# A change to a kernel

A Trainium2 kernel in raw Bass. Each change is traced through the code before it is run; then its result is given, and at the end why.

## The inputs

The reference program's inputs, by name, type and shape:

~~~text
x: float32 [4, 256, 256]
ctx_512: float32 [4, 256, 64]
g_xattn: float32 [2]
g_ffn: float32 [2]
L0_xattn_W_k: float32 [64, 64]
L0_xattn_b_k: float32 [64]
L0_xattn_ln_gamma: float32 [256]
L0_xattn_ln_beta: float32 [256]
L0_ffn_router_w: float32 [8, 256]
L0_ffn_gate_w: float32 [8, 688, 256]
L0_ffn_up_w: float32 [8, 688, 256]
L0_ffn_down_w: float32 [8, 256, 688]
L1_xattn_W: float32 [1, 128]
L1_xattn_b: float32 [1]
L1_ffn_gate_w: float32 [15, 256]
L1_ffn_w1: float32 [15, 176, 256]
L1_ffn_w2: float32 [15, 256, 176]
L1_ffn_w3: float32 [15, 176, 256]
L1_ffn_sw1: float32 [176, 256]
L1_ffn_sw2: float32 [256, 176]
L1_ffn_sw3: float32 [176, 256]
~~~

## The kernel

This version passes the check below. Parts that the changes do not touch are left out, as marked.

~~~python
import concourse.bass as bass
from concourse import mybir
from contextlib import ExitStack
P = 128
B, N, H, D = 4, 256, 256, 64
T = B * N
NT = T // P
KH = H // P
E0, F0 = 8, 688
E1, F1 = 15, 176
SHARED = 0
def most_tiles(experts):
    return min(experts * (T // P), (2 * T + (P - 1) * experts) // P)
S0, S1 = most_tiles(E0), most_tiles(E1)
KF0 = [(j, min(P, F0 - j * P)) for j in range(-(-F0 // P))]
KF1 = [(j, min(P, F1 - j * P)) for j in range(-(-F1 // P))]
CH0 = F0 // 2
GU0, GU1 = KH * 2 * F0, KH * 2 * F1
WD0, WD1 = len(KF0) * H, len(KF1) * H
GUALL = E0 * GU0
WDALL = E0 * WD0
def second_weights():
    had_gu = had_dn = 0
    for k in range(1, E0):
        gu, dn = min(E1 + 1, k * GU0 // GU1), min(E1 + 1, k * WD0 // WD1)
        if gu > had_gu or dn > had_dn:
            yield k, had_gu, gu, had_dn, dn
        had_gu, had_dn = gu, dn
C_ID = 0
C_DESC = C_ID + P
C_THR = C_DESC + 16
C_LT = C_THR + NT
C_SLOT = C_LT + E1 * E1
C_NH = C_SLOT + S1
C_VAL = C_NH + 1
C_PAD = C_VAL + 4 * NT
C_ALL = C_PAD + S1
H_TRI, H_ONE, H_LO, H_ALL = 0, P, 2 * P, 3 * P
EARLY = 3
RING = 4
M_CTX = 0
M_WK = M_CTX + T
M_WJ = M_WK + D
M_WI = M_WJ + P
M_ALL = M_WI + 1
M_ROWS = 80
V_GAMMA, V_BETA, V_GX, V_GF = 0, N, 2 * N, 2 * N + 2
V_ALL = 2 * N + 4
LN_EPS = 1e-5
SIM_EPS = 1e-6
SIM_SCALE = float(N) ** -0.5
NEVER = -3.0e38
def build(nc, x, small, vecs, router, const_f, const_h, gu0, wd0a, wd0b, gu1, wd1a, wd1b, out):
    fp32, fp16, i32 = mybir.dt.float32, mybir.dt.float16, mybir.dt.int32
    ALU = mybir.AluOpType
    ACT = mybir.ActivationFunctionType
    X = mybir.AxisListType.X
    rows = nc.dram_tensor("rows", (T, H), fp32).ap()
    results = nc.dram_tensor("results", (2 * T + S1 * P, H), fp32).ap()
# ... lines 60 to 64 left out
    with ctx:
        def sb(name, shape, dt=fp32):
            return ctx.enter_context(nc.sbuf_tensor(name, shape, dt))
        def sem(name):
            return ctx.enter_context(nc.semaphore(name))
        wgu = sb("wgu", [P, GUALL])
        wdn = sb("wdn", [P, WDALL])
        xs = sb("xs", [P, NT, H])
        xn = sb("xn", [P, NT, H])
        edge = sb("edge", [P, NT, H])
        small_sb = sb("small_sb", [M_ROWS, M_ALL])
        vec_sb = sb("vec_sb", [P, V_ALL])
# ... lines 77 to 84 left out
        kv = sb("kv", [P, NT, D])
        half_si = sb("half_si", [P, NT])
        half_b = sb("half_b", [P, NT])
        pT = sb("pT", [P, 2, H])
        oT = lower[0:D, T:2 * T].rearrange("p (i n) -> p i n", n=P)
        z = sb("z", [P, 4, N])
        e = sb("e", [P, 2, N])
        st = sb("st", [P, NT, 6])
        mv = sb("mv", [P, NT, 2])
        ve = sb("ve", [P, NT])
        rs = sb("rs", [P, NT])
        mx = sb("mx", [P, NT])
        nmx = sb("nmx", [P, NT])
        sm = sb("sm", [P, NT])
        rc = sb("rc", [P, NT])
        cc = sb("cc", [P, NT])
        x_in = sb("x_in", [P, RING, H])
        xT = sb("xT", [P, 2, H])
        th = sb("th", [P, F0])
        hh = sb("hh", [P, F0])
        hT = sb("hT", [P, len(KF0) * P])
        y_sb = sb("y_sb", [P, RING, H])
        lo1 = z[:].bitcast(fp16).rearrange("p a b -> p (a b)").rearrange("p (i n) -> p i n", n=P)
        hi1 = pT[:].bitcast(fp16).rearrange("p a b -> p (a b)")[:, 0:2 * NT * S1].rearrange("p (i s) -> p i s", s=S1)
        hi2 = e[:].bitcast(fp16).rearrange("p a b -> p (a b)")[:, 0:4 * NT * S1].rearrange(
            "p (i q s) -> p i q s", q=2, s=S1)
        val16 = sb("val16", [P, 2 * NT, 2], fp16)
        gu_copy = y_sb[:].rearrange("p r h -> p (r h)")[:, 0:4 * F1].rearrange("p (r f) -> p r f", f=2 * F1)
        free = (E1 + 1) * GU1
        y_got = wgu[:, free:free + 2 * NT * H].rearrange("p (i k h) -> p i k h", k=2, h=H)
        xnT = wgu[:, free + 2 * NT * H:free + 3 * NT * H].rearrange("p (i h) -> p i h", h=H)
        psum = [ctx.enter_context(nc.psum_tensor(f"bank{i}", [P, 512], fp32)) for i in range(8)]
        ident = cf[:, C_ID:C_ID + P]
        x_here = [sem(f"x_here{i}") for i in range(B)]
        small_here, vec_here, router_here = sem("small_here"), sem("vec_here"), sem("router_here")
        const_here, constb_here = sem("const_here"), sem("constb_here")
        w0_here = [sem(f"w0_here{i}") for i in range(E0)]
        w1_here = [sem(f"w1_here{i}") for i, _ in enumerate(second_weights())]
        out_stored = sem("out_stored")
        kvT_done, kv_done, kvT_copied, kv_copied = sem("kvT_done"), sem("kv_done"), sem("kvT_copied"), sem("kv_copied")
        gates_done = sem("gates_done")
        p_var, p_rstd, p_ready = sem("p_var"), sem("p_rstd"), sem("p_ready")
        pT_done, pT_copied = sem("pT_done"), sem("pT_copied")
        oT_done, oT_copied, sim_done = sem("oT_done"), sem("oT_copied"), sem("sim_done")
        s_var, s_rstd, s_read, z_scaled = sem("s_var"), sem("s_rstd"), sem("s_read"), sem("z_scaled")
        gamma_ready, z_ready, exp_done = sem("gamma_ready"), sem("z_ready"), sem("exp_done")
        dve_step = sem("dve_step")
        pool_step = sem("pool_step")
        x2_var, x2_rstd = sem("x2_var"), sem("x2_rstd")
        mix_ready, mixed = sem("mix_ready"), sem("mixed")
        norm_ready = sem("norm_ready")
        half_shared, gu_copied, z_copied, z_added = (
            sem("half_shared"), sem("gu_copied"), sem("z_copied"), sem("z_added"))
        sj_done, si_done, si_copied, edge_th, edge_c_ready, edge_ready = (
            sem("sj_done"), sem("si_done"), sem("si_copied"), sem("edge_th"), sem("edge_c_ready"), sem("edge_ready"))
        kept, filled = {}, [0]
        LARGEST = {"oh": 2 * NT * E1, "w12": 2 * NT * E1, "A": (NT + 1) * E1, "cmp": E1 * NT,
                   "lt": E1 * E1, "scmp": S1 * (E1 - 1), "place": 2 * NT, "lo": 2 * NT, "hi": 2 * NT, "lof": 2 * NT, "L": NT * E1, "L2": NT * E1, "w": NT * E1, "R2": NT * E1}
        STAY = ("c1", "c2", "tok", "dst", "owner")
        def work(name, *shape, dt=fp32):
            if name not in kept:
                most = LARGEST.get(name, S1)
                if name == "scmp":
# ... lines 148 to 159 left out
                return flat
            if len(shape) == 2:
                return flat.rearrange("p (a b) -> p a b", b=shape[1])
            return flat.rearrange("p (a b c) -> p a b c", b=shape[1], c=shape[2])
        class Mixture:
            def __init__(m, n, experts, tiles, kf, chunk, ahead):
                m.split = 4 if n == 0 else 1
                m.n, m.E, m.S, m.kf, m.ahead = n, experts, tiles, kf, ahead
                m.logits = [psum[6][:, 0:(NT - 2) * experts].rearrange("p (i e) -> p i e", e=experts),
                            psum[2 + n][:, 0:2 * experts].rearrange("p (i e) -> p i e", e=experts)]
                m.ranks = psum[0 if n == 0 else 2][:, 0:(NT + 1) * experts].rearrange("p (i e) -> p i e", e=experts)
                m.inverse = psum[3][:, 0:2 * tiles].rearrange("p (q s) -> p q s", q=2)
                m.var, m.rstd, m.xn_ready = sem(f"var{n}"), sem(f"rstd{n}"), sem(f"xn_ready{n}")
                m.xnT_done, m.xnT_copied = sem(f"xnT_done{n}"), sem(f"xnT_copied{n}")
                m.logits_done, m.picked = sem(f"logits_done{n}"), sem(f"picked{n}")
                m.shifted, m.exps = sem(f"shifted{n}"), sem(f"exps{n}")
                m.ranks_done = sem(f"ranks_done{n}")
                m.onehots_ready, m.inverse_done = sem(f"onehots_ready{n}"), sem(f"inverse_done{n}")
                m.tokens_ready, m.targets_ready = sem(f"tokens_ready{n}"), sem(f"targets_ready{n}")
                m.experts_ready = sem(f"experts_ready{n}")
                m.rows_stored = sem(f"rows_stored{n}")
                m.x_loaded = [sem(f"x_loaded{n}{r}") for r in range(RING)]
                m.xT_done, m.xT_copied = sem(f"xT_done{n}"), sem(f"xT_copied{n}")
                m.gu_done, m.th_done, m.h_made = sem(f"gu_done{n}"), sem(f"th_done{n}"), sem(f"h_made{n}")
                m.hT_done = sem(f"hT_done{n}")
# ... lines 185 to 205 left out
        mix = [Mixture(0, E0, S0, KF0, CH0, 1), Mixture(1, E1, S1, KF1, F1, 2)]
        def steps(eng, step, total, full):
            for s in range(RING):
                step(s, s)
            groups = full // RING
            with eng.Fori(1, groups) as j:
                for r in range(RING):
                    step(j * RING + r, r)
            for s in range(RING * groups, total):
                step(s, s % RING)
        def landed(n, r):
            return n * (16 // RING) + (16 - 16 // RING * r)
        def since(eng, semaphore, value):
            if not isinstance(value, int) or value > 0:
                eng.wait_ge(semaphore, value)
        def below(s, limit):
            return not isinstance(s, int) or s < limit
        SCORES = (3, 4, 5, 7)
        block = ctx.enter_context(nc.Block())
        @block.sync
        def _(sp):
            for b in range(B):
                sp.dma_start(xs[:, 2 * b:2 * b + 2, :], x_t[:, 2 * b:2 * b + 2, :]).then_inc(x_here[b], 16)
            sp.dma_start(router_sb[:], router).then_inc(router_here, 16)
            sp.dma_start(ch[:], const_h).then_inc(constb_here, 16)
# ... lines 231 to 235 left out
            for m in mix:
                for b in range(B):
                    sp.wait_ge(m.xn_ready, 2 * b + 2)
                    sp.dma_start(rows_t[:, 2 * b:2 * b + 2, :], xn[:, 2 * b:2 * b + 2, :]).then_inc(m.rows_stored, 16)
                if m is mix[0]:
                    for n, (k, gu_a, gu_z, dn_a, dn_z) in enumerate(second_weights()):
# ... lines 242 to 258 left out
            for i in range(NT):
                sp.wait_ge(mix[1].x_new, i + 1)
                sp.dma_start(out_t[:, i, :], xs[:, i, :]).then_inc(out_stored, 16)
            sp.wait_ge(out_stored, 16 * NT)
        @block.gpsimd
        def _(pool):
            minus_half = cf[:, C_NH:C_NH + 1].to_broadcast([P, 2])
            pool.wait_ge(const_here, 16)
            def rstd(b, var, ready):
                pool.wait_ge(var, b + 1)
                nc.gpsimd.tensor_tensor(rs[:, 2 * b:2 * b + 2], ve[:, 2 * b:2 * b + 2], minus_half,
                                        ALU.pow).then_inc(ready, 1)
            def scale_z(i):
                pool.wait_ge(s_read, i + 1)
                nc.gpsimd.tensor_tensor(z[:, i % 4, :], z[:, i % 4, :], gamma16[:], ALU.mult).then_inc(z_scaled, 1)
            for b in range(B):
                rstd(b, p_var, p_rstd)
# ... lines 276 to 285 left out
            def gather(m, t):
                nc.gpsimd.indirect_dma_start(
                    out=x_in[:, t % RING, :], out_offset=None, in_=rows,
                    in_offset=bass.IndirectOffsetOnAxis(ap=m.tok[:, t:t + 1], axis=0)).then_inc(m.x_loaded[t % RING], 16)
            def scatter(m, s):
                nc.gpsimd.indirect_dma_start(
                    out=results, out_offset=bass.IndirectOffsetOnAxis(ap=m.dst[:, s:s + 1], axis=0),
                    in_=y_sb[:, s % RING, :], in_offset=None).then_inc(m.y_stored[s % RING], 16)
            def ready_to_gather(m):
                pool.wait_ge(m.tokens_ready, 1)
                pool.wait_ge(m.rows_stored, 16 * B)
# ... lines 297 to 310 left out
            def finish_edge(s):
                if s < RING:
                    for i in range(2 * s, 2 * s + 2):
                        pool.wait_ge(edge_th, i + 1)
                        nc.gpsimd.tensor_scalar(edge[:, i, :], edge[:, i, :], edge_c[:, 0:1], edge_c[:, 0:1],
                                                ALU.mult, ALU.add).then_inc(edge_ready, 1)
# ... lines 317 to 325 left out
            def hidden_shared(i):
                cols = slice(i % 2 * F1, (i % 2 + 1) * F1)
                pool.wait_ge(gu_copied, 2 * i + 2)
                since(pool, m1.hT_done, i - 1)
                nc.gpsimd.tensor_tensor(hh[:, cols], th[:, cols], gu_copy[:, i % 2, 0:F1],
                                        ALU.mult).then_inc(half_shared, 1)
                pool.wait_ge(half_shared, i + 1)
                nc.gpsimd.tensor_tensor(hh[:, cols], hh[:, cols], gu_copy[:, i % 2, F1:2 * F1],
                                        ALU.mult).then_inc(m1.h_made, 1)
            hidden_shared(0)
            hidden_shared(1)
            for i in range(NT):
                if i + 2 < NT:
                    hidden_shared(i + 2)
                pool.wait_ge(z_copied, i + 1)
                nc.gpsimd.tensor_tensor(xs[:, i, :], edge[:, i, :], xs[:, i, :], ALU.add).then_inc(z_added, 1)
                if i >= EARLY:
                    if i == EARLY:
# ... lines 344 to 347 left out
        def _(act):
# ... lines 349 to 351 left out
            act.wait_ge(vec_here, 16)
            nc.scalar.activation(tg[:], vec_sb[:, V_GX:V_GX + 4], ACT.Tanh).then_inc(gates_done, 1)
            act.wait_ge(kv_done, 1)
            nc.scalar.activation(kv[:].rearrange("p i d -> p (i d)"), psum[5][:, :], ACT.Copy).then_inc(kv_copied, 1)
            def copy_keys(h):
                act.wait_ge(kvT_done, h + 1)
                nc.scalar.activation(kvT[:, h * 512:(h + 1) * 512], psum[3 + 3 * h][0:D, :], ACT.Copy).then_inc(kvT_copied, 1)
            def copy_pT(i):
                act.wait_ge(pT_done, i + 1)
                since(act, oT_done, i - 1)
                nc.scalar.activation(pT[:, i % 2, :], psum[i % 2][:, 0:H], ACT.Copy).then_inc(pT_copied, 1)
            def copy_oT(i):
                act.wait_ge(oT_done, i + 1)
                nc.scalar.activation(oT[:, i, :], psum[2][0:D, 0:P], ACT.Copy).then_inc(oT_copied, 1)
            def exps(b):
                for i in (2 * b, 2 * b + 1):
                    act.wait_ge(z_ready, b + 1)
                    nc.scalar.activation(e[:, i % 2, :], z[:, i % 4, :], ACT.Exp, bias=nmx[:, i:i + 1],
                                         accum_out=sm[:, i:i + 1]).then_inc(exp_done, 1)
            def copy_xnT(m, i, dst):
                act.wait_ge(m.xnT_done, i + 1)
                nc.scalar.activation(dst, psum[i % 2][:, 0:H], ACT.Copy).then_inc(m.xnT_copied, 1)
            copy_pT(0)
            copy_pT(1)
            copy_keys(0)
            copy_oT(0)
            copy_pT(2)
            copy_oT(1)
            copy_pT(3)
            copy_oT(2)
            copy_keys(1)
            for i in range(3, NT):
                if i + 1 < NT:
                    copy_pT(i + 1)
                copy_oT(i)
                if i == 5:
                    exps(0)
            act.wait_ge(si_done, 1)
            nc.scalar.activation(half_si[:], psum[2][:, 0:NT], ACT.Copy, scale=0.5).then_inc(si_copied, 1)
            act.wait_ge(si_copied, 1)
            act.wait_ge(sj_done, 2)
            for i in range(NT):
                b = i // 2
                nc.scalar.activation(edge[:, i, :], psum[6 - 6 * (b // 2)][:, (b % 2) * N:(b % 2 + 1) * N], ACT.Tanh,
                                     bias=half_si[:, i:i + 1], scale=0.5).then_inc(edge_th, 1)
            for b in range(1, B):
                exps(b)
                for i in (2 * b - 2, 2 * b - 1):
                    copy_xnT(mix[0], i, xT[:, i % 2, :])
            for i in (NT - 2, NT - 1):
                copy_xnT(mix[0], i, xT[:, i % 2, :])
            def route_exps(m):
                act.wait_ge(m.shifted, 1)
                nc.scalar.activation(m.ed, m.d, ACT.Exp).then_inc(m.exps, 1)
                if m.n == 1:
                    nc.scalar.activation(m.L2.rearrange("p i e -> p (i e)"),
                                         m.L2.rearrange("p i e -> p (i e)"), ACT.Exp).then_inc(m.exps, 1)
            route_exps(mix[0])
            def tanh_half(m, t, r):
                if m.n == 0:
                    for c in range(2):
                        act.wait_ge(m.gu_done, 2 * t + c + 1)
                        since(act, m.h_made, 2 * (t - 1) + c + 1)
                        nc.scalar.activation(th[:, c * CH0:(c + 1) * CH0], psum[2 * c][:, 0:CH0], ACT.Tanh,
                                             scale=0.5).then_inc(m.th_done, 1)
                else:
                    act.wait_ge(m.gu_done, t + 1)
                    since(act, m.h_made, t - 1)
                    nc.scalar.activation(th[:, r * F1:(r + 1) * F1], psum[r][:, 0:F1], ACT.Tanh,
                                         scale=0.5).then_inc(m.th_done, 1)
            def copy_hT(m, s, r):
                act.wait_ge(m.hT_done, s + 1)
                n = 512 if m.n == 0 else P
                nc.scalar.activation(hT[:, 0:n], psum[4][:, 0:n], ACT.Copy, scale=0.5).then_inc(m.hT_copied_a, 1)
            m = mix[0]
            tanh_half(m, 0, 0)
            def step0(s, r):
                copy_hT(m, s, r)
                if below(s, m.S - 1):
                    tanh_half(m, s + 1, (r + 1) % 2)
                act.wait_ge(m.y_done, s + 1)
                if not isinstance(s, int) or s >= RING:
                    act.wait_ge(m.y_stored[r], s * 4 - 4 * r)
                nc.scalar.activation(y_sb[:, r, :], psum[7][:, 0:H], ACT.Copy).then_inc(m.y_copied, 1)
            steps(act, step0, m.S, m.S - 1)
            m1 = mix[1]
            def mix_rows(b):
                act.wait_ge(mix_ready, b + 1)
                for i in (2 * b, 2 * b + 1):
                    nc.scalar.activation(xn[:, i, :], xs[:, i, :], ACT.Identity, bias=nmx[:, i:i + 1],
                                         scale=cc[:, i:i + 1]).then_inc(mixed, 1)
            def norm_rows(b):
                act.wait_ge(norm_ready, b + 1)
                for i in (2 * b, 2 * b + 1):
                    nc.scalar.activation(xn[:, i, :], xs[:, i, :], ACT.Identity, bias=rc[:, i:i + 1],
                                         scale=rs[:, i:i + 1]).then_inc(m1.xn_ready, 1)
            def copy_xnTs(b):
                for i in (2 * b, 2 * b + 1):
                    copy_xnT(m1, i, xnT[:, i, :])
            mix_rows(0)
            mix_rows(1)
            mix_rows(2)
            norm_rows(0)
            mix_rows(3)
            for b in range(1, B):
                norm_rows(b)
                copy_xnTs(b - 1)
            copy_xnTs(B - 1)
            def act_on_shared(i):
                tanh_half(m1, i, i % 2)
                nc.scalar.activation(gu_copy[:, i % 2, :], psum[i % 2][:, 0:2 * F1], ACT.Copy).then_inc(gu_copied, 1)
                cols = slice(i % 2 * F1, (i % 2 + 1) * F1)
                act.wait_ge(m1.th_done, i + 1)
                nc.scalar.activation(th[:, cols], th[:, cols], ACT.Identity,
                                     bias=cf[:, C_SLOT + 1:C_SLOT + 2]).then_inc(gu_copied, 1)
            act_on_shared(0)
            act_on_shared(1)
            for i in range(NT):
                act.wait_ge(m1.hT_done, i + 1)
                nc.scalar.activation(hT[:, 0:P], psum[4][:, 0:P], ACT.Copy, scale=0.5).then_inc(m1.hT_copied_a, 1)
                nc.scalar.activation(hT[0:KF1[-1][1], P:2 * P], psum[5][0:KF1[-1][1], 0:P], ACT.Copy,
                                     scale=0.5).then_inc(m1.hT_copied_v, 1)
                if i + 2 < NT:
                    act_on_shared(i + 2)
                if i == NT - 1:
                    tanh_half(m1, NT, 0)
                act.wait_ge(m1.y_done, i + 1)
                nc.scalar.activation(edge[:, i, :], psum[7][:, 0:H], ACT.Copy, scale=tg[:, 3:4]).then_inc(z_copied, 1)
                if i == 1:
                    route_exps(m1)
            tanh_half(m1, NT + 1, 1)
            def step1(s, r):
                copy_hT(m1, s + NT, r)
                if below(s, m1.S - 2):
                    tanh_half(m1, s + (NT + 2), r % 2)
                act.wait_ge(m1.y_done, s + (NT + 1))
                if not isinstance(s, int) or s >= RING:
                    act.wait_ge(m1.y_stored[r], s * 4 - 4 * r)
                nc.scalar.activation(y_sb[:, r, :], psum[7][:, 0:H], ACT.Copy).then_inc(m1.y_copied, 1)
            steps(act, step1, m1.S, m1.S - 2)
        @block.vector
        def _(dve):
            count = [0]
            def then(instruction):
                count[0] += 1
                instruction.then_inc(dve_step, 1)
                dve.wait_ge(dve_step, count[0])
            def did(instruction):
                count[0] += 1
                instruction.then_inc(dve_step, 1)
                return count[0]
            def after(n):
                dve.wait_ge(dve_step, n)
            def stats(src, b, eps, scale, signal):
                tiles = (2 * b, 2 * b + 1)
                ends = [did(nc.vector.bn_stats(st[:, i, :], src(i))) for i in tiles]
                for i, end in zip(tiles, ends):
                    after(end)
                    last = did(nc.vector.bn_aggr(mv[:, i, :], st[:, i, :]))
                after(last)
                nc.vector.tensor_scalar(ve[:, 2 * b:2 * b + 2], mv[:, 2 * b:2 * b + 2, 1], scale, eps,
                                        ALU.mult, ALU.add).then_inc(signal, 1)
            def rows_of_x(i):
                return xs[:, i, :]
            def x_norm(b, rstd, signal):
                dve.wait_ge(rstd, b + 1)
                for i in (2 * b, 2 * b + 1):
                    nc.vector.tensor_scalar(xn[:, i, :], xs[:, i, :], mv[:, i, 0:1], rs[:, i:i + 1],
                                            ALU.subtract, ALU.mult).then_inc(signal, 1)
            for b in range(B + 1):
                if b < B:
                    dve.wait_ge(x_here[b], 16)
                    stats(rows_of_x, b, LN_EPS, 1.0, p_var)
                if b >= 1:
                    x_norm(b - 1, p_rstd, p_ready)
            dve.wait_ge(vec_here, 16)
            dve.wait_ge(gates_done, 1)
            nc.vector.tensor_scalar(gamma16[:], vec_sb[:, V_GAMMA:V_GAMMA + N], SIM_SCALE, None,
                                    ALU.mult).then_inc(gamma_ready, 1)
            nc.vector.tensor_scalar(edge_c[:, 0:1], tg[:, 1:2], 0.3, None, ALU.mult).then_inc(edge_c_ready, 1)
            nc.vector.tensor_scalar(edge_c[:, 1:2], tg[:, 1:2], 0.4, None, ALU.mult)
            nc.vector.tensor_copy(val16[:].rearrange("p i q -> p (i q)"), cf[:, C_VAL:C_VAL + 4 * NT])
            def score_bank(i):
                return psum[SCORES[i % 4]][:, 0:N]
            def score_stats(b):
                dve.wait_ge(sim_done, 2 * b + 2)
                stats(score_bank, b, SIM_EPS, SIM_SCALE * SIM_SCALE, s_var)
            def score_norm(b):
                dve.wait_ge(s_rstd, b + 1)
                for i in (2 * b, 2 * b + 1):
                    nc.vector.tensor_scalar(z[:, i % 4, :], score_bank(i), mv[:, i, 0:1], rs[:, i:i + 1],
                                            ALU.subtract, ALU.mult).then_inc(s_read, 1)
            def score_shift(b):
                for i in (2 * b, 2 * b + 1):
                    dve.wait_ge(z_scaled, i + 1)
                    last = did(nc.vector.tensor_tensor_reduce(
                        out=z[:, i % 4, :], in0=z[:, i % 4, :], in1=vec_sb[:, V_BETA:V_BETA + N], scale=1.0,
                        scalar=NEVER, op0=ALU.add, op1=ALU.max, accum_out=mx[:, i:i + 1]))
                after(last)
                nc.vector.tensor_scalar(nmx[:, 2 * b:2 * b + 2], mx[:, 2 * b:2 * b + 2], -1.0, None,
                                        ALU.mult).then_inc(z_ready, 1)
            def attend(b):
                dve.wait_ge(exp_done, 2 * b + 2)
                then(nc.vector.reciprocal(rc[:, 2 * b:2 * b + 2], sm[:, 2 * b:2 * b + 2]))
                then(nc.vector.tensor_scalar(cc[:, 2 * b:2 * b + 2], rc[:, 2 * b:2 * b + 2], tg[:, 0:1], None,
                                             ALU.mult))
                for i in (2 * b, 2 * b + 1):
                    last = did(nc.vector.scalar_tensor_tensor(
                        out=xs[:, i, :], in0=e[:, i % 2, :], scalar=cc[:, i:i + 1], in1=xs[:, i, :],
                        op0=ALU.mult, op1=ALU.add))
                after(last)
                stats(rows_of_x, b, LN_EPS, 1.0, mix[0].var)
            score_stats(0)
            for b in range(B):
                score_norm(b)
                if b >= 1:
                    attend(b - 1)
                if b + 1 < B:
                    score_stats(b + 1)
                score_shift(b)
                if b >= 1:
                    x_norm(b - 1, mix[0].rstd, mix[0].xn_ready)
            attend(B - 1)
            x_norm(B - 1, mix[0].rstd, mix[0].xn_ready)
            def route(m):
                E = m.E
                desc = cf[:, C_DESC:C_DESC + E].unsqueeze(1).to_broadcast([P, NT, E])
                lt = cf[:, C_LT:C_LT + E1 * E1].rearrange("p (a b) -> p a b", a=E1)[:, 0:E, 0:E]
                def wide(v):
                    return v.unsqueeze(2).to_broadcast([P, v.shape[1], E])
                def first_best(i, logits, best, onehot):
                    then(nc.vector.tensor_reduce(out=best, in_=logits, axis=X, op=ALU.max))
                    then(nc.vector.tensor_tensor(m.w[:, i], logits, wide(best), ALU.is_equal))
                    then(nc.vector.tensor_tensor(m.w[:, i], m.w[:, i], desc[:, i], ALU.mult))
                    then(nc.vector.tensor_reduce(out=m.m[:, i], in_=m.w[:, i], axis=X, op=ALU.max))
                    then(nc.vector.tensor_tensor(onehot, m.w[:, i], wide(m.m[:, i]), ALU.is_equal))
                nc.vector.memset(m.A[:, NT, :], 0.0)
                parts = (slice(0, NT - 2), slice(NT - 2, NT))
                for i, logits in zip(parts, m.logits):
                    dve.wait_ge(m.logits_done, i.stop)
# ... lines 592 to 597 left out
                if m.n == 1:
                    for i, logits in zip(parts, m.logits):
                        nc.vector.tensor_tensor(m.L2[:, i], logits, wide(m.v1[:, i]), ALU.subtract)
                nc.vector.tensor_tensor(m.d, m.v2, m.v1, ALU.subtract).then_inc(m.shifted, 1)
                dve.wait_ge(m.ranks_done, 1)
                then(nc.vector.tensor_tensor(
# ... lines 604 to 639 left out
                nc.vector.scalar_tensor_tensor(out=m.dst, in0=m.inverse[:, 1, :], scalar=-1.0, in1=m.pad,
                                               op0=ALU.add, op1=ALU.add).then_inc(m.targets_ready, 1)
                dve.wait_ge(m.exps, m.n + 1)
                if m.n == 0:
                    then(nc.vector.tensor_scalar(m.den, m.ed, 1.0, None, ALU.add))
# ... lines 645 to 650 left out
            def copy_hT(m, s, r):
                dve.wait_ge(m.hT_done, s + 1)
                if m.n == 0:
                    nc.vector.tensor_scalar(hT[:, 512:640], psum[5][:, 0:P], 0.5, None, ALU.mult)
                    nc.vector.tensor_scalar(hT[0:KF0[-1][1], 640:768], psum[5][0:KF0[-1][1], P:2 * P], 0.5, None,
                                            ALU.mult).then_inc(m.hT_copied_v, 1)
                else:
                    nc.vector.tensor_scalar(hT[0:KF1[-1][1], P:2 * P], psum[5][0:KF1[-1][1], 0:P], 0.5, None,
                                            ALU.mult).then_inc(m.hT_copied_v, 1)
# ... lines 660 to 680 left out
            def copy_xT(m, t, r):
                dve.wait_ge(m.xT_done, t + 1)
                nc.vector.tensor_copy(xT[:, r, :], psum[6][:, 0:H]).then_inc(m.xT_copied, 1)
            m = mix[0]
            copy_xT(m, 0, 0)
            hidden(m, 0, 0, m.half)
            copy_xT(m, 1, 1)
            def step0(s, r):
                copy_hT(m, s, r)
                if below(s, m.S - 1):
                    hidden(m, s + 1, r, m.half, (0,))
                if below(s, m.S - 2):
                    copy_xT(m, s + 2, r % 2)
                if below(s, m.S - 1):
                    hidden(m, s + 1, r, m.half, (1,))
            steps(dve, step0, m.S, m.S - 2)
            def combine(m, b):
                dve.wait_ge(m.y_here[b], 16)
                ends = [did(nc.vector.scalar_tensor_tensor(
                    out=xs[:, i, :], in0=y_got[:, i, 0, :], scalar=m.c1[:, i:i + 1], in1=xs[:, i, :],
                    op0=ALU.mult, op1=ALU.add)) for i in (2 * b, 2 * b + 1)]
                for i, end in zip((2 * b, 2 * b + 1), ends):
                    after(end)
                    nc.vector.scalar_tensor_tensor(
                        out=xs[:, i, :], in0=y_got[:, i, 1, :], scalar=m.c2[:, i:i + 1], in1=xs[:, i, :],
                        op0=ALU.mult, op1=ALU.add).then_inc(m.x_new, 1)
            m1 = mix[1]
            def second(b):
                combine(mix[0], b)
                dve.wait_ge(mix[0].x_new, 2 * b + 2)
                stats(rows_of_x, b, LN_EPS, 1.0, x2_var)
            def mix_terms(b):
                two = slice(2 * b, 2 * b + 2)
                dve.wait_ge(x2_rstd, b + 1)
                then(nc.vector.tensor_scalar(rc[:, two], rs[:, two], edge_c[:, 1:2], None, ALU.mult))
                nc.vector.tensor_scalar(cc[:, two], rc[:, two], 1.0, None, ALU.add)
                nc.vector.scalar_tensor_tensor(out=nmx[:, two], in0=mv[:, two, 0], scalar=-1.0, in1=rc[:, two],
                                               op0=ALU.mult, op1=ALU.mult).then_inc(mix_ready, 1)
            def add_edge(b):
                for i in (2 * b, 2 * b + 1):
                    dve.wait_ge(mixed, i + 1)
                    last = did(nc.vector.tensor_tensor(xs[:, i, :], edge[:, i, :], xn[:, i, :], ALU.add))
                after(last)
                stats(rows_of_x, b, LN_EPS, 1.0, m1.var)
            def norm_terms(b):
                two = slice(2 * b, 2 * b + 2)
                dve.wait_ge(m1.rstd, b + 1)
                nc.vector.scalar_tensor_tensor(out=rc[:, two], in0=mv[:, two, 0], scalar=-1.0, in1=rs[:, two],
                                               op0=ALU.mult, op1=ALU.mult).then_inc(norm_ready, 1)
            dve.wait_ge(edge_ready, NT)
            second(0)
            second(1)
            mix_terms(0)
            for b in range(B):
                if b + 2 < B:
                    second(b + 2)
                if b + 1 < B:
                    mix_terms(b + 1)
                add_edge(b)
                if b >= 1:
                    norm_terms(b - 1)
            norm_terms(B - 1)
            route(m1)
            copy_xT(m1, 0, 0)
            copy_xT(m1, 1, 1)
            dve.wait_ge(m1.h_made, NT)
            hidden(m1, NT, 0, m1.half)
            copy_xT(m1, 2, 0)
            hidden(m1, NT + 1, 1, m1.half)
            def step1(s, r):
                copy_hT(m1, s + NT, r)
                if below(s, m1.S - 3):
                    copy_xT(m1, s + 3, (r + 1) % 2)
                if below(s, m1.S - 2):
                    hidden(m1, s + (NT + 2), r % 2, m1.half)
# ... lines 756 to 760 left out
        def _(pe):
            mm = nc.tensor.matmul
            def turn(dst, src):
                return nc.tensor.transpose(dst, src, cf[:, C_ID:C_ID + P])
            pe.wait_ge(small_here, 16)
            ctx_all = small_sb[0:D + 1, M_CTX:M_CTX + T]
            wk = small_sb[0:D + 1, M_WK:M_WK + D]
            for i in range(NT):
                last = mm(psum[5][:, i * D:(i + 1) * D], ctx_all[:, i * P:(i + 1) * P], wk, start=True, stop=True)
            last.then_inc(kv_done, 1)
            pe.wait_ge(const_here, 16)
            def keys(h):
                mm(psum[3 + 3 * h][0:D, :], wk, ctx_all[:, h * 512:(h + 1) * 512], start=True,
                   stop=True).then_inc(kvT_done, 1)
            def turn_p(i):
                pe.wait_ge(p_ready, i + 1)
                since(pe, pT_copied, i - 1)
                for k in range(KH):
                    last = turn(psum[i % 2][:, k * P:(k + 1) * P], xn[:, i, k * P:(k + 1) * P])
                last.then_inc(pT_done, 1)
            def attend(i):
                if i == 0:
                    pe.wait_ge(kv_copied, 1)
                pe.wait_ge(pT_copied, i + 1)
                since(pe, oT_copied, i)
                for k in range(KH):
                    last = mm(psum[2][0:D, 0:P], kv[:, 2 * (i // 2) + k, :], pT[:, i % 2, k * P:(k + 1) * P],
                              start=(k == 0), stop=(k == KH - 1))
                last.then_inc(oT_done, 1)
            def score(i):
                pe.wait_ge(kvT_copied, 1 + i // 4)
                pe.wait_ge(oT_copied, i + 1)
                since(pe, s_read, i - 3)
                b = i // 2
                mm(psum[SCORES[i % 4]][:, 0:N], oT[:, i, :], kvT[:, b * N:(b + 1) * N], start=True,
                   stop=True).then_inc(sim_done, 1)
            def turn_xn(m, i):
                pe.wait_ge(m.xn_ready, i + 1)
                since(pe, m.xnT_copied, i - 1)
                for k in range(KH):
                    last = turn(psum[i % 2][:, k * P:(k + 1) * P], xn[:, i, k * P:(k + 1) * P])
                last.then_inc(m.xnT_done, 1)
            def logits(m, i, src):
                pe.wait_ge(m.xnT_copied, i + 1)
                rw = router_sb[:, :, 0:E0] if m.n == 0 else router_sb[:, :, E0:E0 + E1]
                for k in range(KH):
                    last = mm(m.logits[i // (NT - 2)][:, i % (NT - 2), :], src[:, k * P:(k + 1) * P], rw[:, k, :],
                              start=(k == 0), stop=(k == KH - 1))
                last.then_inc(m.logits_done, 1)
            def ranks(m):
                pe.wait_ge(m.picked, 1)
                mm(m.ranks, ch[:, H_TRI:H_TRI + P], m.A, start=True, stop=False)
                for i in range(NT):
                    last = mm(m.ranks[:, i + 1:NT + 1, :], ch[:, H_ONE:H_ONE + P],
                              m.A[:, i:i + 1, :].to_broadcast([P, NT - i, m.E]), start=False, stop=(i == NT - 1))
                last.then_inc(m.ranks_done, 1)
            def inverse(m):
                for i in range(2 * NT):
                    pe.wait_ge(m.onehots_ready, i + 1)
                    last = mm(m.inverse, lo1[:, i, :], hi2[:, i, :, 0:m.S], start=(i == 0), stop=(i == 2 * NT - 1))
                last.then_inc(m.inverse_done, 1)
            turn_p(0)
            turn_p(1)
            keys(0)
            attend(0)
            turn_p(2)
            attend(1)
            score(0)
            turn_p(3)
            score(1)
            attend(2)
            keys(1)
            wj = small_sb[0:D + 1, M_WJ:M_WJ + P]
            wi = small_sb[0:D + 1, M_WI:M_WI + 1]
            def edges(h):
                mm(psum[6 - 6 * h][:, :], wj, ctx_all[:, h * 512:(h + 1) * 512], start=True,
                   stop=True).then_inc(sj_done, 1)
            for i in range(3, NT):
                if i + 1 < NT:
                    turn_p(i + 1)
                attend(i)
                if i <= 4:
                    score(i - 1)
                if i == 4:
                    pe.wait_ge(kvT_copied, 2)
                    edges(0)
            score(4)
            score(5)
            pe.wait_ge(oT_copied, NT)
            for i in range(NT):
                last = mm(psum[2][:, i:i + 1], ctx_all[:, i * P:(i + 1) * P], wi, start=True, stop=True)
            last.then_inc(si_done, 1)
            pe.wait_ge(pT_copied, NT)
            edges(1)
            pe.wait_ge(router_here, 16)
            pe.wait_ge(edge_th, NT)
            turn_xn(mix[0], 0)
            for i in range(NT):
                if i == 1:
                    score(6)
                    score(7)
                if i + 1 < NT:
                    turn_xn(mix[0], i + 1)
                logits(mix[0], i, xT[:, i % 2, :])
            pe.wait_ge(constb_here, 16)
            ranks(mix[0])
            inverse(mix[0])
            def turn_x(m, t, r):
                pe.wait_ge(m.x_loaded[r], landed(t, r))
                since(pe, m.xT_copied, t)
                for k in range(KH):
                    last = turn(psum[6][:, k * P:(k + 1) * P], x_in[:, r, k * P:(k + 1) * P])
                last.then_inc(m.xT_done, 1)
            def turn_h(m, s, r):
                base = 0 if m.n == 0 else r * F1
                pe.wait_ge(m.h_made, (s + 1) * (2 if m.n == 0 else 1))
                for j, n in m.kf:
                    bank, col = (4, j * P) if j < m.split else (5, (j - m.split) * P)
                    last = nc.tensor.transpose(psum[bank][0:n, col:col + P],
                                               hh[:, base + j * P:base + j * P + n], cf[:, C_ID:C_ID + P])
                last.then_inc(m.hT_done, 1)
            def down(m, s, wd):
                pe.wait_ge(m.hT_copied_a, s + 1)
                pe.wait_ge(m.hT_copied_v, s + 1)
                for j, n in m.kf:
                    last = mm(psum[7][:, 0:H], hT[0:n, j * P:(j + 1) * P], wd(j, n),
                              start=(j == 0), stop=(j == len(m.kf) - 1))
                last.then_inc(m.y_done, 1)
            m = mix[0]
            def owner(m, t):
                return pe.value_load(m.owner[0:1, bass.ds(t, 1)], min_val=0, max_val=m.E - 1)
            def gate_up0(t, r):
                at = owner(m, t) * GU0
                pe.wait_ge(m.xT_copied, t + 1)
                for c in range(2):
                    since(pe, m.h_made, 2 * (t - 1) + c + 1)
                    for g in range(2):
                        for k in range(KH):
                            last = mm(psum[2 * c + g][:, 0:CH0], xT[:, r, k * P:(k + 1) * P],
                                      wgu[:, bass.ds(at + (k * 4 + 2 * c + g) * CH0, CH0)],
                                      start=(k == 0), stop=(k == KH - 1))
                    last.then_inc(m.gu_done, 1)
            def down0(s, r):
                at = owner(m, s) * WD0
                since(pe, m.y_copied, s)
                down(m, s, lambda j, n: wdn[0:n, bass.ds(at + j * H, H)])
# ... lines 907 to 911 left out
            def step0(s, r):
                turn_h(m, s, r)
                if isinstance(s, int) and s < RING:
                    for n in ([s + 1] if s < RING - 1 else range(RING, E0)):
                        pe.wait_ge(w0_here[n], 48)
                if below(s, m.S - 1):
                    gate_up0(s + 1, (r + 1) % 2)
                if below(s, m.S - 2):
                    turn_x(m, s + 2, (r + 2) % RING)
                down0(s, r)
            steps(pe, step0, m.S, m.S - 2)
            m1 = mix[1]
            def gate_up1(t, r, src, at):
                since(pe, m1.h_made, t - 1)
                for k in range(KH):
                    last = mm(psum[r][:, 0:2 * F1], src[:, k * P:(k + 1) * P],
                              wgu[:, bass.ds(at + k * 2 * F1, 2 * F1)], start=(k == 0), stop=(k == KH - 1))
                last.then_inc(m1.gu_done, 1)
            def gate_up_slots(t, r):
                at = owner(m1, t) * GU1 + GU1
                pe.wait_ge(m1.xT_copied, t + 1)
                gate_up1(t + NT, r, xT[:, r, :], at)
# ... lines 934 to 959 left out
            def step1(s, r):
                turn_h(m1, s + NT, r % 2)
                if below(s, m1.S - 2):
                    gate_up_slots(s + 2, r % 2)
                if below(s, m1.S - 3):
                    turn_x(m1, s + 3, (r + 3) % RING)
                if isinstance(s, int) and s == 0:
                    pe.wait_ge(z_copied, NT)
                at = owner(m1, s) * WD1 + WD1
                since(pe, m1.y_copied, s)
                down(m1, s + NT, lambda j, n: wdn[0:n, bass.ds(at + j * H, H)])
# ... lines 971 to 987 left out
def kernel(**inputs):
# ... lines 989 to 1004 left out
    def split(w, halves):
        e, f, _ = w.shape
        return w.reshape(e, halves, f // halves, KH, P).transpose(0, 4, 3, 1, 2)
    def shared_first(w, s):
        return np.concatenate([s[None], w], 0)
# ... lines 1010 to 1014 left out
    cut = (len(KF0) - 1) * P
# ... lines 1016 to 1025 left out
    aps = [nc.dram_tensor(k, v.shape, mybir.dt.from_np(v.dtype), kind="ExternalInput").ap() for k, v in arrays.items()]
    out = nc.dram_tensor("out", (T, H), mybir.dt.float32, kind="ExternalOutput").ap()
# ... lines 1028 to 1031 left out
~~~

## The check

Each version is built for the chip and then run in the instruction-level simulator with its race detector on. The run must end, and the outputs must be finite and agree with the reference within bounds. A version can fail by a data race, a semaphore race, a deadlock, NaN or inf, wrong values, a read of memory that it has not written, or a refusal by the build. The simulator fills memory that was never written with NaN and refuses most reads of bytes that still belong to an earlier tile.

## Change 1, to the kernel above

~~~diff
--- before.py
+++ after.py
@@ -98,6 +98,7 @@
         sm = sb("sm", [P, NT])
         rc = sb("rc", [P, NT])
         cc = sb("cc", [P, NT])
+        off = sb("off", [P, NT])
         x_in = sb("x_in", [P, RING, H])
         xT = sb("xT", [P, 2, H])
         th = sb("th", [P, F0])
@@ -126,13 +127,13 @@
         p_var, p_rstd, p_ready = sem("p_var"), sem("p_rstd"), sem("p_ready")
         pT_done, pT_copied = sem("pT_done"), sem("pT_copied")
         oT_done, oT_copied, sim_done = sem("oT_done"), sem("oT_copied"), sem("sim_done")
-        s_var, s_rstd, s_read, z_scaled = sem("s_var"), sem("s_rstd"), sem("s_read"), sem("z_scaled")
+        s_var, s_rstd, s_terms, s_read, z_scaled = (
+            sem("s_var"), sem("s_rstd"), sem("s_terms"), sem("s_read"), sem("z_scaled"))
         gamma_ready, z_ready, exp_done = sem("gamma_ready"), sem("z_ready"), sem("exp_done")
         dve_step = sem("dve_step")
         pool_step = sem("pool_step")
         x2_var, x2_rstd = sem("x2_var"), sem("x2_rstd")
         mix_ready, mixed = sem("mix_ready"), sem("mixed")
-        norm_ready = sem("norm_ready")
         half_shared, gu_copied, z_copied, z_added = (
             sem("half_shared"), sem("gu_copied"), sem("z_copied"), sem("z_added"))
         sj_done, si_done, si_copied, edge_th, edge_c_ready, edge_ready = (
@@ -169,6 +170,7 @@
                             psum[2 + n][:, 0:2 * experts].rearrange("p (i e) -> p i e", e=experts)]
                 m.ranks = psum[0 if n == 0 else 2][:, 0:(NT + 1) * experts].rearrange("p (i e) -> p i e", e=experts)
                 m.inverse = psum[3][:, 0:2 * tiles].rearrange("p (q s) -> p q s", q=2)
+                m.terms = sem(f"terms{n}")
                 m.var, m.rstd, m.xn_ready = sem(f"var{n}"), sem(f"rstd{n}"), sem(f"xn_ready{n}")
                 m.xnT_done, m.xnT_copied = sem(f"xnT_done{n}"), sem(f"xnT_copied{n}")
                 m.logits_done, m.picked = sem(f"logits_done{n}"), sem(f"picked{n}")
@@ -368,6 +370,16 @@
                     act.wait_ge(z_ready, b + 1)
                     nc.scalar.activation(e[:, i % 2, :], z[:, i % 4, :], ACT.Exp, bias=nmx[:, i:i + 1],
                                          accum_out=sm[:, i:i + 1]).then_inc(exp_done, 1)
+            def norm_scores(b):
+                act.wait_ge(s_terms, b + 1)
+                for i in (2 * b, 2 * b + 1):
+                    nc.scalar.activation(z[:, i % 4, :], psum[SCORES[i % 4]][:, 0:N], ACT.Identity,
+                                         bias=off[:, i:i + 1], scale=rs[:, i:i + 1]).then_inc(s_read, 1)
+            def norm_rows(m, b):
+                act.wait_ge(m.terms, b + 1)
+                for i in (2 * b, 2 * b + 1):
+                    nc.scalar.activation(xn[:, i, :], xs[:, i, :], ACT.Identity, bias=off[:, i:i + 1],
+                                         scale=rs[:, i:i + 1]).then_inc(m.xn_ready, 1)
             def copy_xnT(m, i, dst):
                 act.wait_ge(m.xnT_done, i + 1)
                 nc.scalar.activation(dst, psum[i % 2][:, 0:H], ACT.Copy).then_inc(m.xnT_copied, 1)
@@ -380,26 +392,41 @@
             copy_pT(3)
             copy_oT(2)
             copy_keys(1)
+            norm_scores(0)
             for i in range(3, NT):
                 if i + 1 < NT:
                     copy_pT(i + 1)
                 copy_oT(i)
                 if i == 5:
                     exps(0)
+            norm_scores(1)
             act.wait_ge(si_done, 1)
             nc.scalar.activation(half_si[:], psum[2][:, 0:NT], ACT.Copy, scale=0.5).then_inc(si_copied, 1)
-            act.wait_ge(si_copied, 1)
-            act.wait_ge(sj_done, 2)
-            for i in range(NT):
-                b = i // 2
-                nc.scalar.activation(edge[:, i, :], psum[6 - 6 * (b // 2)][:, (b % 2) * N:(b % 2 + 1) * N], ACT.Tanh,
-                                     bias=half_si[:, i:i + 1], scale=0.5).then_inc(edge_th, 1)
-            for b in range(1, B):
-                exps(b)
-                for i in (2 * b - 2, 2 * b - 1):
+            def edge_tanh(h):
+                act.wait_ge(sj_done, h + 1)
+                for i in range(4 * h, 4 * h + 4):
+                    if i == 0:
+                        act.wait_ge(si_copied, 1)
+                    nc.scalar.activation(edge[:, i, :], psum[6 - 5 * h][:, (i // 2 % 2) * N:(i // 2 % 2 + 1) * N],
+                                         ACT.Tanh, bias=half_si[:, i:i + 1], scale=0.5).then_inc(edge_th, 1)
+            def copy_xnTs0(b):
+                for i in (2 * b, 2 * b + 1):
                     copy_xnT(mix[0], i, xT[:, i % 2, :])
-            for i in (NT - 2, NT - 1):
-                copy_xnT(mix[0], i, xT[:, i % 2, :])
+            edge_tanh(0)
+            exps(1)
+            edge_tanh(1)
+            norm_scores(2)
+            norm_rows(mix[0], 0)
+            exps(2)
+            norm_scores(3)
+            copy_xnTs0(0)
+            norm_rows(mix[0], 1)
+            exps(3)
+            copy_xnTs0(1)
+            norm_rows(mix[0], 2)
+            copy_xnTs0(2)
+            norm_rows(mix[0], 3)
+            copy_xnTs0(3)
             def route_exps(m):
                 act.wait_ge(m.shifted, 1)
                 nc.scalar.activation(m.ed, m.d, ACT.Exp).then_inc(m.exps, 1)
@@ -440,21 +467,16 @@
                 for i in (2 * b, 2 * b + 1):
                     nc.scalar.activation(xn[:, i, :], xs[:, i, :], ACT.Identity, bias=nmx[:, i:i + 1],
                                          scale=cc[:, i:i + 1]).then_inc(mixed, 1)
-            def norm_rows(b):
-                act.wait_ge(norm_ready, b + 1)
-                for i in (2 * b, 2 * b + 1):
-                    nc.scalar.activation(xn[:, i, :], xs[:, i, :], ACT.Identity, bias=rc[:, i:i + 1],
-                                         scale=rs[:, i:i + 1]).then_inc(m1.xn_ready, 1)
             def copy_xnTs(b):
                 for i in (2 * b, 2 * b + 1):
                     copy_xnT(m1, i, xnT[:, i, :])
             mix_rows(0)
             mix_rows(1)
             mix_rows(2)
-            norm_rows(0)
+            norm_rows(m1, 0)
             mix_rows(3)
             for b in range(1, B):
-                norm_rows(b)
+                norm_rows(m1, b)
                 copy_xnTs(b - 1)
             copy_xnTs(B - 1)
             def act_on_shared(i):
@@ -536,11 +558,11 @@
             def score_stats(b):
                 dve.wait_ge(sim_done, 2 * b + 2)
                 stats(score_bank, b, SIM_EPS, SIM_SCALE * SIM_SCALE, s_var)
-            def score_norm(b):
-                dve.wait_ge(s_rstd, b + 1)
-                for i in (2 * b, 2 * b + 1):
-                    nc.vector.tensor_scalar(z[:, i % 4, :], score_bank(i), mv[:, i, 0:1], rs[:, i:i + 1],
-                                            ALU.subtract, ALU.mult).then_inc(s_read, 1)
+            def norm_terms(b, rstd, signal):
+                two = slice(2 * b, 2 * b + 2)
+                dve.wait_ge(rstd, b + 1)
+                nc.vector.scalar_tensor_tensor(out=off[:, two], in0=mv[:, two, 0], scalar=-1.0, in1=rs[:, two],
+                                               op0=ALU.mult, op1=ALU.mult).then_inc(signal, 1)
             def score_shift(b):
                 for i in (2 * b, 2 * b + 1):
                     dve.wait_ge(z_scaled, i + 1)
@@ -563,16 +585,16 @@
                 stats(rows_of_x, b, LN_EPS, 1.0, mix[0].var)
             score_stats(0)
             for b in range(B):
-                score_norm(b)
+                norm_terms(b, s_rstd, s_terms)
                 if b >= 1:
                     attend(b - 1)
                 if b + 1 < B:
                     score_stats(b + 1)
                 score_shift(b)
                 if b >= 1:
-                    x_norm(b - 1, mix[0].rstd, mix[0].xn_ready)
+                    norm_terms(b - 1, mix[0].rstd, mix[0].terms)
             attend(B - 1)
-            x_norm(B - 1, mix[0].rstd, mix[0].xn_ready)
+            norm_terms(B - 1, mix[0].rstd, mix[0].terms)
             def route(m):
                 E = m.E
                 desc = cf[:, C_DESC:C_DESC + E].unsqueeze(1).to_broadcast([P, NT, E])
@@ -722,11 +744,6 @@
                     last = did(nc.vector.tensor_tensor(xs[:, i, :], edge[:, i, :], xn[:, i, :], ALU.add))
                 after(last)
                 stats(rows_of_x, b, LN_EPS, 1.0, m1.var)
-            def norm_terms(b):
-                two = slice(2 * b, 2 * b + 2)
-                dve.wait_ge(m1.rstd, b + 1)
-                nc.vector.scalar_tensor_tensor(out=rc[:, two], in0=mv[:, two, 0], scalar=-1.0, in1=rs[:, two],
-                                               op0=ALU.mult, op1=ALU.mult).then_inc(norm_ready, 1)
             dve.wait_ge(edge_ready, NT)
             second(0)
             second(1)
@@ -738,8 +755,8 @@
                     mix_terms(b + 1)
                 add_edge(b)
                 if b >= 1:
-                    norm_terms(b - 1)
-            norm_terms(B - 1)
+                    norm_terms(b - 1, m1.rstd, m1.terms)
+            norm_terms(B - 1, m1.rstd, m1.terms)
             route(m1)
             copy_xT(m1, 0, 0)
             copy_xT(m1, 1, 1)
@@ -833,7 +850,7 @@
             wj = small_sb[0:D + 1, M_WJ:M_WJ + P]
             wi = small_sb[0:D + 1, M_WI:M_WI + 1]
             def edges(h):
-                mm(psum[6 - 6 * h][:, :], wj, ctx_all[:, h * 512:(h + 1) * 512], start=True,
+                mm(psum[6 - 5 * h][:, :], wj, ctx_all[:, h * 512:(h + 1) * 512], start=True,
                    stop=True).then_inc(sj_done, 1)
             for i in range(3, NT):
                 if i + 1 < NT:
@@ -853,8 +870,8 @@
             pe.wait_ge(pT_copied, NT)
             edges(1)
             pe.wait_ge(router_here, 16)
+            turn_xn(mix[0], 0)
             pe.wait_ge(edge_th, NT)
-            turn_xn(mix[0], 0)
             for i in range(NT):
                 if i == 1:
                     score(6)
~~~

### Trace

1. Hunks, in the diff's order.
- New SBUF tensor `off`, [128, 8] fp32, 32 bytes per partition.
- New semaphore `s_terms`; `norm_ready` removed.
- New `m.terms` per mixture.
- ACT gains `norm_scores(b)` (reads the score banks, `off`, `rs`; writes `z`; increments `s_read`) and `norm_rows(m, b)` (reads `xs`, `off`, `rs`; writes `xn`; increments `m.xn_ready`).
- ACT order rewritten: `norm_scores(0)` after `copy_keys(1)`, `norm_scores(1)` after the copy loop, then `edge_tanh`, `exps`, `norm_rows` and `copy_xnTs0` interleaved.
- The old ACT `norm_rows(b)` is removed; its calls become `norm_rows(m1, b)`.
- DVE `score_norm` is replaced by `norm_terms(b, rstd, signal)` writing `off`; the two attention-phase `x_norm` calls become `norm_terms`; the old `norm_terms` writing `rc` goes.
- `edges(1)` moves from bank 0 to bank 1, on PE and in the ACT tanh.
- PE issues `turn_xn(mix[0], 0)` before `edge_th` reaches NT.

2. `off`: is it written before each read? `norm_terms` writes `off[:, two]` and increments `s_terms` or `m.terms`; ACT waits `b + 1` on the same semaphore. The second write to a pair, for mix[0], follows `attend(b)`, which waits `exp_done` 2b+2. The exp used `z` that passed `s_read`, `z_scaled` and `z_ready`, so ACT had already read the first `off`. The m1 write follows `route(mix[0])`, which waits `logits_done`, itself behind `xn_ready`. Ordered. Operands are [P,2] SBUF tensors with an immediate, and [P,1] bias and scale on ACT, both legal.

3. `rs`: could Pool overwrite it while ACT still reads? For mix[0] pair b, Pool waits `m.var`, signalled after `attend(b)` and hence after `exp_done` 2b+2. `norm_scores(b)` is complete by then through `z`.

4. `z` slots: `norm_scores(2)` writes slots 0 and 1, last read by `exps(0)`, whose `exp_done` 2 DVE's `attend(0)` waits for before `norm_terms(2)` raises `s_terms` to 3; DVE's and Pool's last touches lie behind `z_ready` 1, which ACT waited for. `norm_scores(3)` writes slots 2 and 3 after `exps(1)`, whose `exp_done` 4 `attend(1)` waits for ahead of `norm_terms(3)`. Nothing wrong with the slots.

5. `xn`: `norm_rows(mix[0], b)` overwrites rows that `turn_p(i)` read. ACT waited `pT_done` in `copy_pT(i)` for all eight before reaching it. Closed.

6. Banks: `edges(1)` writes bank 1 after `pe.wait_ge(pT_copied, NT)`. `turn_xn(mix[0], 0)` writes bank 0, also free after that wait. Bank 1 is next written by `turn_xn(mix[0], 1)`, which is behind `pe.wait_ge(edge_th, NT)`. The ACT expression `6 - 5 * h` matches the PE one: 6, then 1.

7. Waits, first trips. Does `norm_scores(0)` progress? It needs `s_terms` 1, hence `s_rstd` 1, `s_var` 1, and `sim_done` 2 from `score(0)` and `score(1)`. Those need `oT_copied` 1 and 2, done by `copy_oT(0)` and `copy_oT(1)` earlier on ACT. Progress. PE then runs score(2) and score(3) in its loop, and `score(4)`, `score(5)` need `s_read` 1 and 2, which are given.

8. Middle trips. `norm_scores(1)` needs `s_terms` 2. DVE at b = 0 does `norm_terms(0)`, `score_stats(1)` with `sim_done` 4, and `score_shift(0)`; then b = 1 gives `s_terms` 2. `exps(0)` at i == 5 lets `attend(0)` pass. `score_stats(2)` needs `sim_done` 6, available. `score_shift(1)` gives `z_ready` 2, so `exps(1)` passes. `edge_tanh(0)` and `edge_tanh(1)` need `sj_done` 1 and 2; `edges(1)` waits only on `pT_copied`. `norm_terms(0, mix[0].rstd, ...)` then gives `terms0` 1. At b = 2 DVE gives `s_terms` 3, so `norm_scores(2)` passes, then `norm_rows(mix[0], 0)` raises `xn_ready` to 2. Pool's call order is left out; nothing here needs guessing it, because the waits of `rstd` and `scale_z` are printed.

9. Next ACT item: `exps(2)`, which waits `z_ready` 3. Who gives it? DVE `score_shift(2)`. In trip b = 2 DVE runs `norm_terms(2)`, `attend(1)` (`exp_done` 4, given), then `score_stats(3)` since `b + 1 < B`, and only afterwards `score_shift(2)`. `score_stats(3)` does `dve.wait_ge(sim_done, 8)`.

10. Who raises `sim_done` to 8? Only `score(6)` and `score(7)`, issued by PE in the loop under `if i == 1`. Trip i = 0 must finish first: `turn_xn(mix[0], 1)` (`xn_ready` 2, given), then `logits(mix[0], 0, ...)`, whose first line is `pe.wait_ge(m.xnT_copied, i + 1)`, value 1.

11. Who raises `xnT_copied0` to 1? Only ACT `copy_xnT(mix[0], 0, ...)`, in `copy_xnTs0(0)`. The new ACT order is `norm_rows(mix[0], 0)`, `exps(2)`, `norm_scores(3)`, `copy_xnTs0(0)`. So the copy stands behind `exps(2)`.
The cycle is: ACT `exps(2)` waits for DVE `score_shift(2)`, which is behind `score_stats(3)`; that waits for PE `score(7)`, behind `logits(0)`; that waits for ACT `copy_xnTs0(0)`, behind `exps(2)`. Each engine takes its own stream in order; the Trainium skill gives ACT and DVE as strict FIFO and lets PE pull only weight loads ahead, so nothing slips past a wait.

12. Was this cycle absent earlier? The old ACT order was `exps(1)`, copies of tiles 0 and 1, then `exps(2)`. `xnT_copied` reached 1 without `z_ready` 3, so `score(6)` and `score(7)` ran. The reorder creates the cycle. `norm_scores(3)` before `copy_xnTs0(0)` makes a second one: `s_terms` 4 needs `s_rstd` 4, `s_var` 4 and again `sim_done` 8.

13. Remaining places. `norm_rows(m1, b)` waits `m1.terms` b+1, given by `norm_terms(b, m1.rstd, m1.terms)`; `norm_rows(m1, 0)` before `mix_rows(3)` keeps the old order, and `rc` is no longer overwritten. These lines would not be reached.

14. Weighing: the buffers, banks and new semaphores are ordered where traced. The wait cycle through `z_ready` 3, `sim_done` 8 and `xnT_copied0` 1 depends on no timing and holds on every schedule. The run is expected to stop with ACT, DVE and PE each waiting, before any output is stored.

Verdict before the run: it deadlocks (chance of passing: 2 in 100).

### Result

The version deadlocked.

~~~text
DeadlockException: Deadlock detected!
simulate(): machine quiescent with 43 timeline(s) still parked — deadlock:
  core 0 I-1386: parked on SemWait { wait: SyncWait { sync_type: semaphore, id: 136, ant_name: Some("sim_done"), wait_mode: sem_ge_imm, wait_value: Some(8), wait_reg: None }, receive_overhead_ns: 7 }
  core 0 I-189: parked on SemWait { wait: SyncWait { sync_type: semaphore, id: 137, ant_name: Some("s_var"), wait_mode: sem_ge_imm, wait_value: Some(4), wait_reg: None }, receive_overhead_ns: 35 }
[cut]
~~~

## Trying a fix

Steps 9 to 12 found it: `sim_done` at 8 is DVE's `score_stats(3)`, and `s_var` at 4 is the Pool wait it starves; the rest is cut. `copy_xnTs0(0)` must precede both `exps(2)` and `norm_scores(3)`, which also breaks step 12's second cycle.

~~~diff
--- before.py
+++ after.py
@@ -418,7 +418,7 @@
             norm_scores(2)
             norm_rows(mix[0], 0)
+            copy_xnTs0(0)
             exps(2)
             norm_scores(3)
-            copy_xnTs0(0)
             norm_rows(mix[0], 1)
             exps(3)
~~~

The moved copies need only `xnT_done` 2, which PE gives before `logits(mix[0], 0, ...)`; `score(6)` and `score(7)` then have `s_read` 4. `copy_xnTs0(1)` may stay behind `exps(3)`, since `z_ready` 4 needs no later score. No space or count is added. The risk is a race in the new `off`, `z` or `xn` traffic, or the left-out Pool order; the printed chains close these, so a pass is likely. Chance of passing: 90 in 100.

The patched version passed the check.

The pass confirms that moving `copy_xnTs0(0)` cures the fault; no chip ran it. `exps(2)` and `norm_scores(3)` no longer go ahead of those copies. "must precede" is too strong: issuing `score(6)` and `score(7)` before `logits(mix[0], 0, ...)` would also break both cycles. That `s_var` at 4 is Pool's rests on a left-out call, and "the printed chains close these" overlooks left-out Pool calls.

## Why change 1 failed

The rule comes from the code: each engine's waits stand in its own stream, so a copy is held by every wait ahead of it. In the older kernel the `if i == 1` placement was safe, because `act` copied tiles 0 and 1 before `exps(2)`.

The Trainium skill's page on hangs names an unsatisfiable set of semaphore waits as a cause, so a chip would hang too (not run).

The trace in hindsight. The verdict was right; steps 9 to 12 decided it, and the patched version has neither cycle.

Step 8 is false in "`edges(1)` waits only on `pT_copied`": in the `pe` stream it also stands behind `score(4)`, `score(5)` with `s_read` 1 and 2, and `pe.wait_ge(oT_copied, NT)`. All are met, so the outcome holds. Step 13 is false in "`rc` is no longer overwritten": `mix_terms` still writes `rc[:, two]`; only the old `norm_terms` write is gone.

Step 8's "nothing here needs guessing it" does not follow: the printed waits of `rstd` and `scale_z` do not give the order of Pool's calls. `dve` reaching `sim_done` 8 settles that Pool gave `rs` for the first three score pairs and the first mixture pair, and scaled `z` for the first two score pairs.

To carry over. When a change puts new waits ahead of work that other engines wait for, follow each of those waits back through the other engines' streams. Check that none of them reaches work issued behind a wait for that same work.
